# A change to a kernel

A Trainium2 kernel in Tile. Each change is traced through the code before it is run; then its result is given, and at the end why.

## The inputs

From the reference program:

~~~python
kernel_name = 'mk_prb_d1_jaxref_r4_a6d52a'
~~~

The reference program's inputs, by name, type and shape:

~~~text
L0_attn_x: float32 [1, 4096, 256]
L0_attn_Wq: float32 [256, 256]
L0_attn_bq: float32 [256]
L0_attn_Wk: float32 [256, 256]
L0_attn_bk: float32 [256]
L0_attn_Wv: float32 [256, 256]
L0_attn_bv: float32 [256]
L0_attn_Wo: float32 [256, 256]
L0_attn_bo: float32 [256]
L0_attn_gamma: float32 [256]
L0_attn_beta: float32 [256]
L0_attn_W1: float32 [256, 1024]
L0_attn_b1: float32 [1024]
L0_attn_W2: float32 [1024, 256]
L0_attn_b2: float32 [256]
L0_ffn_gate_w: float32 [8, 256]
L0_ffn_gate_b: float32 [8]
L0_ffn_up_w: float32 [8, 816, 256]
L0_ffn_up_b: float32 [8, 816]
L0_ffn_gp_w: float32 [8, 816, 256]
L0_ffn_gp_b: float32 [8, 816]
L0_ffn_down_w: float32 [8, 256, 816]
L0_ffn_down_b: float32 [8, 256]
~~~

## The kernel

This version passes the check below.

~~~python
from contextlib import ExitStack
import concourse.bass as bass
import concourse.tile as tile
from concourse import mybir
from concourse.masks import make_identity
from concourse._compat import with_exitstack
F32 = mybir.dt.float32
F16 = mybir.dt.float16
I32 = mybir.dt.int32
AF = mybir.ActivationFunctionType
ALU = mybir.AluOpType
AX = mybir.AxisListType
ET = mybir.EngineType
PSUM = bass.MemoryType.PSUM
P = 128
S = 4096
D = 256
DC = D // P
H = 8
DH = D // H
WIN = 64
F1 = 1024
FC1 = F1 // P
E = 8
FE = 816
FCE = -(-FE // P)
REM = FE % P
REM_UP = P // 2
FM = FE - REM
FCM = FM // P
NT = S // P
G = 512
NG = S // G
TG = G // P
B = 2 * P
TB = B // P
TILES = (2 * S - E) // P + E
PAIRS = 2 * S // B
SINGLES = TILES - PAIRS * TB
MOST = S // B
MAYBE_PAIRS = (PAIRS - 2, PAIRS - 1)
MAYBE_SINGLES = (0, 1, 2)
PAIR = [(u * TB, TB, u) for u in range(PAIRS)]
SINGLE = [(PAIRS * TB + k, 1, PAIRS + k) for k in range(SINGLES)]
UNITS = [u for u in PAIR if u[2] not in MAYBE_PAIRS]
for _n, _k in enumerate(k for k in range(SINGLES) if k not in MAYBE_SINGLES):
    UNITS.insert(4 * _n + 3, SINGLE[_k])
ALWAYS = len(UNITS)
MAYBE = [SINGLE[0], PAIR[PAIRS - 2], SINGLE[1], PAIR[PAIRS - 1], SINGLE[2]]
UNITS += MAYBE
BLOCKS = len(UNITS)
GW, UW, RW, BW = 0, DC * FM, 2 * DC * FM, 2 * DC * FM + DC * P
GU = BW + 2 * FCM + 1
DN = FCE * D + D
HQ = 4
AHEAD = 4
EPS = 1e-5
MASKED = -1e30
LOWEST = -3e38
@with_exitstack
def block_kernel(ctx: ExitStack, tc: tile.TileContext, a: dict, out: bass.AP):
    nc = tc.nc
    right = tc.default_side
    left = bass.opposite_side(right)
    def pool(stack, name, side=left, bufs=1, **kw):
        return stack.enter_context(
            tc.tile_pool(name=name, bufs=bufs, side=side, reuse_waits="tile", **kw)
        )
    const = pool(ctx, "const")
    small = pool(ctx, "small", bufs=3)
    wexp = pool(ctx, "wexp", bufs=2)
    dram = ctx.enter_context(tc.tile_pool(name="dram", bufs=1, space=bass.MemoryType.DRAM))
    psm = ctx.enter_context(tc.tile_pool(name="psm", bufs=7, space=PSUM))
    pso = ctx.enter_context(tc.tile_pool(name="pso", bufs=1, space=PSUM))
    xnd = dram.tile([S, D], F32, tag="xnd", name="xnd")
    x1d = dram.tile([S, D], F32, tag="x1d", name="x1d")
    done = dram.tile([TILES * P, D], F32, tag="done", name="done")
    def rows(table, at, n):
        return table[at * P : (at + n) * P, :].rearrange("(t p) d -> p t d", p=P)
    def bank(name):
        return psm.tile([P, G], F32, tag="bank", name=name)
    def halves(pb):
        return pb.rearrange("p (t n) -> p t n", t=2)
    ident = const.tile([P, P], F32, tag="ident", name="ident")
    make_identity(nc, ident)
    order = ctx.enter_context(ExitStack())
    order.enter_context(
        tc.manual_schedule(engines={ET.PE, ET.Activation, ET.DVE, ET.Pool, ET.SP})
    )
    def column(name, n, where=const):
        t = where.tile([P, n], F32, tag=name, name=name)
        nc.sync.dma_start(out=t, in_=a[name])
        return t
    def row(name, n=D, where=const):
        t = where.tile([P, n], F32, tag=name, name=name)
        nc.sync.dma_start(out=t, in_=a[name].partition_broadcast(P))
        return t
    def matrix(where, name, n, chunks):
        t = where.tile([P, chunks, n], F32, tag=name, name=name)
        nc.sync.dma_start(out=t, in_=a[name].rearrange("(c p) n -> p c n", p=P))
        return t
    slot = const.tile([P, 2, NT], I32, tag="slot", name="slot")
    share = const.tile([P, 2, NT], F32, tag="share", name="share")
    expert = const.tile([P, BLOCKS], I32, tag="expert", name="expert")
    token = const.tile([P, TILES], I32, tag="token", name="token")
    used = const.tile([P, len(MAYBE)], I32, tag="used", name="used")
    mv2 = const.tile([P, NT, 2], F32, tag="mv2", name="mv2")
    def bcast(ap, n, at):
        shape = list(ap.shape)
        shape.insert(at, n)
        return ap.unsqueeze(at).to_broadcast(shape)
    eps = const.tile([P, 1], F32, tag="eps", name="eps")
    nc.gpsimd.memset(eps, EPS)
    def root_of(mv, n, name):
        y = small.tile([P, n], F32, tag=f"y{n}", name=f"y_{name}")
        nc.scalar.activation(y, mv[:, :, 1], AF.Sqrt, bias=eps)
        return y
    def rstd_of(mv, y, n, name):
        nc.vector.reciprocal(y, y)
        yield
        t = small.tile([P, n], F32, tag=f"t{n}", name=f"t_{name}")
        nc.vector.tensor_tensor(t, y, y, ALU.mult)
        yield
        nc.vector.scalar_tensor_tensor(t, mv[:, :, 1], EPS, t, ALU.add, ALU.mult)
        yield
        nc.vector.tensor_scalar(t, t, -0.5, 1.5, ALU.mult, ALU.add)
        yield
        r = small.tile([P, n], F32, tag=f"r{n}", name=f"r_{name}")
        nc.vector.tensor_tensor(r, y, t, ALU.mult)
        yield r
    def moments(mv, x, name):
        st = small.tile([P, 6], F32, tag="st", name=f"st_{name}")
        nc.vector.bn_stats(st, x)
        nc.vector.bn_aggr(mv, st)
    def expert_of(b):
        column = UNITS[b][2]
        return expert[0:1, column : column + 1]
    def load_gu(b):
        e = nc.sync.value_load(expert_of(b), min_val=0, max_val=E - 1)
        w = wexp.tile([P, GU], F32, tag="wg", name=f"wg{b}")
        nc.sync.dma_start(
            out=w, in_=a["gate_up"][bass.ds(e, 1), :, :].rearrange("e p n -> p (e n)")
        )
        return w
    def load_down(b):
        e = nc.sync.value_load(expert_of(b), min_val=0, max_val=E - 1)
        w = wexp.tile([P, DN], F32, tag="wd", name=f"wd{b}")
        nc.sync.dma_start(out=w, in_=a["down"][bass.ds(e, 1), :, :].rearrange("e p n -> p (e n)"))
        return w
    att = ctx.enter_context(ExitStack())
    wqkv = pool(att, "wqkv", right)
    mask = wqkv.tile([P, 4, 2 * P], F32, tag="mask", name="mask")
    bqs = wqkv.tile([P, DC], F32, tag="bqs", name="bqs")
    xnT = wqkv.tile([P, DC, S + 2 * WIN], F32, tag="xnT", name="xnT")
    nc.gpsimd.memset(xnT[:, :, 0:WIN], 0.0)
    nc.gpsimd.memset(xnT[:, :, S + WIN :], 0.0)
    kv = pool(att, "kv", right)
    kts, qts, vts = {}, {}, {}
    def project(w, c, lo, n, name):
        pb = bank(f"{name}_{c}")
        for k in range(DC):
            nc.tensor.matmul(
                pb[:, 0:n],
                w[:, k, c * P : (c + 1) * P],
                xnT[:, k, lo : lo + n],
                start=(k == 0),
                stop=(k == DC - 1),
            )
        return pb
    def keys(g, c):
        list(keys_(g, c))
    def queries(g, c, early):
        list(queries_(g, c, early))
    def values(b, n, early):
        list(values_(b, n, early))
    def keys_(g, c):
        n = G if g < NG else P
        if g < NG and c == 0:
            kts[g] = kv.tile([P, DC, G + P], F32, tag="kt", name=f"kt{g}", bufs=AHEAD + 1)
        pb = project(Wk, c, g * G, n, f"k{g}")
        yield
        bias = bk[:, c : c + 1]
        if g < NG:
            nc.scalar.activation(kts[g][:, c, 0:G], pb, AF.Identity, bias=bias)
        if g > 0:
            nc.scalar.activation(kts[g - 1][:, c, G:], pb[:, 0:P], AF.Identity, bias=bias)
    def queries_(g, c, early):
        if c == 0:
            qts[g] = kv.tile([P, DC, G], F32, tag="qt", name=f"qt{g}", bufs=AHEAD)
        pb = project(Wq, c, WIN + g * G, G, f"q{g}")
        yield
        if early:
            nc.scalar.activation(
                qts[g][:, c, :],
                pb,
                AF.Identity,
                bias=bqs[:, c : c + 1],
                scale=float(DH) ** -0.5,
            )
        else:
            nc.vector.tensor_scalar(
                qts[g][:, c, :], pb, bq[:, c : c + 1], float(DH) ** -0.5, ALU.add, ALU.mult
            )
    def values_(b, n, early):
        vt = kv.tile([P, n, D], F32, tag=f"vt{n}", name=f"vt{b}", bufs=2 * AHEAD + 2 if n == 2 else 1)
        pb = halves(bank(f"v{b}"))
        for t in range(n):
            for k in range(DC):
                nc.tensor.matmul(
                    pb[:, t, :],
                    xnT[:, k, (b + t) * P : (b + t + 1) * P],
                    Wv[:, k, :],
                    start=(k == 0),
                    stop=(k == DC - 1),
                )
        for t in range(n):
            vts[b + t] = vt[:, t, :]
        yield
        if early:
            nc.scalar.copy(vt, pb[:, 0:n, :])
        else:
            nc.vector.tensor_copy(vt, pb[:, 0:n, :])
    def make_mask():
        nc.gpsimd.memset(mask, 0.0)
        for kind in range(4):
            def keep(base, step, channel, m=mask[:, kind, :]):
                nc.gpsimd.affine_select(
                    out=m,
                    in_=m,
                    compare_op=ALU.is_ge,
                    fill=MASKED,
                    base=base,
                    pattern=[[step, 2 * P]],
                    channel_multiplier=channel,
                )
            keep(0, 1, -1)
            keep(2 * WIN, -1, 1)
            if kind == 0:
                keep(-WIN, 1, 0)
            if kind == 3:
                keep(2 * P - WIN - 1, -1, 0)
    with ExitStack() as early:
        route = pool(early, "route")
        def cube(name, n=1):
            shape = [P, NT, E] if n == 1 else [P, n, NT, E]
            return route.tile(shape, F32, tag=name, name=name)
        def col(name, n=1):
            shape = [P, NT] if n == 1 else [P, n, NT]
            return route.tile(shape, F32, tag=name, name=name)
        warm = small.tile([P, 1], F32, tag="warm", name="warm")
        nc.scalar.activation(warm, eps, AF.Sqrt)
        def counted(name, pattern, base, channel, shape, dtype=F32):
            whole = route.tile([P] + shape, I32, tag=f"{name}_i", name=f"{name}_i")
            nc.gpsimd.iota(whole, pattern, base=base, channel_multiplier=channel)
            t = route.tile([P] + shape, dtype, tag=name, name=name)
            nc.gpsimd.tensor_copy(t, whole)
            return t
        idx = counted("idx", [[0, NT], [1, E]], -E, 0, [NT, E])
        PAD = NT // 2
        run = [
            route.tile([P, PAD + NT, E], F16, tag=f"run{k}", name=f"run{k}") for k in range(2)
        ]
        for k in range(2):
            nc.gpsimd.memset(run[k][:, 0:PAD, :], 0.0)
        below = route.tile([P, P], F16, tag="below", name="below")
        ones = route.tile([P, P], F16, tag="ones", name="ones")
        nc.gpsimd.memset(ones, 1.0)
        nc.gpsimd.memset(below, 1.0)
        nc.gpsimd.affine_select(
            out=below,
            in_=below,
            compare_op=ALU.is_gt,
            fill=0.0,
            base=0,
            pattern=[[1, P]],
            channel_multiplier=-1,
        )
        edge = counted("edge", [[P, 2], [B, MOST]], 0, 0, [2, MOST])
        ends = [
            route.tile([P, 2, E + E], F32, tag=f"ends{k}", name=f"ends{k}") for k in range(2)
        ]
        for k in range(2):
            nc.gpsimd.memset(ends[k][:, :, 0:E], 0.0)
        QT = NT // 2
        once = {n: counted(f"once{n}", [[1, n]], 0, 0, [n], F16) for n in (P, TILES)}
        number = counted("number", [[P, NT]], -S // 2, 1, [NT], F16)
        pair_i = route.tile([P, BLOCKS + 1], I32, tag="pair_i", name="pair_i")
        nc.gpsimd.iota(pair_i[:, 0:PAIRS], [[1, PAIRS]], base=0, channel_multiplier=0)
        nc.gpsimd.iota(
            pair_i[:, PAIRS:], [[1, (SINGLES + 1) // TB], [0, TB]], base=PAIRS, channel_multiplier=0
        )
        pair_no = route.tile([P, BLOCKS + 1], F32, tag="pair_no", name="pair_no")
        nc.gpsimd.tensor_copy(pair_no, pair_i)
        single_no = counted("single_no", [[-1, SINGLES]], SINGLES - 1, 0, [SINGLES])
        reach = route.tile([P, 2, len(MAYBE)], F32, tag="reach", name="reach")
        for n, (first, tiles, _) in enumerate(MAYBE):
            nc.gpsimd.memset(reach[:, 0, n : n + 1], float(first))
            nc.gpsimd.memset(reach[:, 1, n : n + 1], float(TILES - (first + tiles - 1)))
        lg = cube("lg")
        with ExitStack() as ln:
            xin = pool(ln, "xin", bufs=4)
            mvs, xs, xns, roots, scales = {}, {}, {}, {}, {}
            def load(g):
                xs[g] = xin.tile([P, TG, D], F32, tag="x", name=f"x{g}")
                nc.sync.dma_start(out=xs[g], in_=rows(a["x"], g * TG, TG))
            def scaling(g):
                r = None
                for r in rstd_of(mvs[g], roots[g], TG, f"a{g}"):
                    yield
                shift = small.tile([P, TG], F32, tag="shift", name=f"shift{g}")
                nc.vector.scalar_tensor_tensor(
                    shift, mvs[g][:, :, 0], -1.0, r, ALU.mult, ALU.mult
                )
                scales[g] = (r, shift)
            def stats(g):
                pieces = scaling(g - 1) if g > 0 else iter(())
                if g < NG:
                    mvs[g] = small.tile([P, TG, 2], F32, tag="mv", name=f"mv{g}")
                    sts = small.tile([P, TG, 6], F32, tag="sts", name=f"sts{g}")
                    for t in range(TG):
                        nc.vector.bn_stats(sts[:, t, :], xs[g][:, t, :])
                        if t > 0:
                            if t > 1:
                                next(pieces, None)
                            nc.vector.bn_aggr(mvs[g][:, t - 1, :], sts[:, t - 1, :])
                            next(pieces, None)
                    nc.vector.bn_aggr(mvs[g][:, TG - 1, :], sts[:, TG - 1, :])
                list(pieces)
            def root(g):
                roots[g] = root_of(mvs[g], TG, f"a{g}")
            def normal(g):
                r, shift = scales[g]
                xns[g] = xin.tile([P, TG, D], F32, tag="xn", name=f"xn{g}", bufs=3)
                mine = 0 if 0 < g < NG - 1 else 2
                for t in range(TG):
                    to, x, scale, add = (
                        xns[g][:, t, :],
                        xs[g][:, t, :],
                        r[:, t : t + 1],
                        shift[:, t : t + 1],
                    )
                    if t >= mine:
                        nc.gpsimd.tensor_scalar(to, x, scale, add, ALU.mult, ALU.add)
                    else:
                        nc.scalar.activation(to, x, AF.Identity, bias=add, scale=scale)
            def turn(g):
                for c in range(DC):
                    pt = bank(f"ptx{g}_{c}")
                    for t in range(TG):
                        nc.tensor.transpose(
                            pt[:, t * P : (t + 1) * P], xns[g][:, t, c * P : (c + 1) * P], ident
                        )
                    to = xnT[:, c, WIN + g * G : WIN + (g + 1) * G]
                    if c > 0 and g == NG - 1:
                        nc.vector.tensor_copy(to, pt)
                    else:
                        nc.scalar.copy(to, pt)
                nc.sync.dma_start(out=rows(xnd, g * TG, TG), in_=xns[g])
            pls = {}
            def logits(g):
                pls[g] = pl = bank(f"pl{g}")
                n = P // TG
                for c in range(DC):
                    for t in range(TG):
                        lo = WIN + g * G + t * P
                        nc.tensor.matmul(
                            pl[t * n : (t + 1) * n, 0:P],
                            gate_w[:, c, :],
                            xnT[:, c, lo : lo + P],
                            start=(c == 0),
                            stop=(c == DC - 1),
                        )
                lt = route.tile([P, P], F32, tag="lt", name=f"lt{g}", bufs=2)
                return lt
            def logits_by_token(g, lt):
                nc.tensor.transpose(pls[g][:, P : 2 * P], lt, ident)
            def add_bias(g):
                pl = pls.pop(g)
                nc.vector.tensor_tensor(
                    lg[:, g * TG : (g + 1) * TG, :],
                    pl[:, P : 2 * P].rearrange("p (t n) -> p t n", t=TG)[:, :, 0:E],
                    bcast(gate_b, TG, 1),
                    ALU.add,
                )
            def work():
                for g in range(AHEAD + 1):
                    for c in range(DC):
                        yield keys_(g, c)
                    if g == AHEAD:
                        break
                    for c in range(DC):
                        yield queries_(g, c, True)
                    if g == 0:
                        list(values_(0, 1, True))
                    for t in range(1, TG, 2):
                        yield values_(g * TG + t, 2, True)
            def deal(n):
                for _ in range(n):
                    list(next(todo))
            todo = work()
            lts = {}
            for g in range(4):
                load(g)
                if g == 0:
                    gate_w = matrix(const, "gate_w", P // TG, DC)
                    gate_b = row("gate_b", E)
                elif g == 1:
                    Wk, bk = matrix(wqkv, "Wk", D, DC), column("bk", DC)
                elif g == 2:
                    Wq, bq = matrix(wqkv, "Wq", D, DC), column("bq", DC)
            Wv, Wo = matrix(wqkv, "Wv", D, DC), matrix(wqkv, "Wo", D, DC)
            bv, bo = column("bv", DC, wqkv), row("bo", where=wqkv)
            copies = iter(())
            for g in range(NG + 3):
                if g <= NG:
                    stats(g)
                if g < NG:
                    root(g)
                if g > 2:
                    lt = lts.pop(g - 3)
                    if g - 3 < NG - 1:
                        nc.scalar.copy(lt, pls[g - 3][:, 0:P])
                    else:
                        nc.vector.tensor_copy(lt, pls[g - 3][:, 0:P])
                    list(copies)
                if 1 < g <= NG + 1:
                    turn(g - 2)
                if 0 < g <= NG:
                    normal(g - 1)
                    if g + 3 < NG:
                        load(g + 3)
                if g == 2:
                    nc.vector.tensor_scalar(bqs, bq, float(DH) ** -0.5, None, ALU.mult)
                if g > 2:
                    logits_by_token(g - 3, lt)
                if g > 3:
                    add_bias(g - 4)
                if 1 < g < NG:
                    copies = next(todo)
                    next(copies)
                if 1 < g <= NG + 1:
                    lts[g - 2] = logits(g - 2)
            deal(1)
            add_bias(NG - 1)
        onehot = pool(early, "onehot", bufs=2)
        def repeated(n):
            t = onehot.tile([P, n, QT], F16, tag=f"all{n}", name=f"all{n}", bufs=1)
            nc.gpsimd.tensor_copy(t, bcast(once[n], QT, 2))
            return t
        row_of, col_of = repeated(P), repeated(TILES)
        make_mask()
        def wide(t):
            return bcast(t, E, 2)
        hots = route.tile([P, 2, NT, E], F16, tag="hots", name="hots")
        def largest(k, values):
            most = col(f"most{k}")
            nc.vector.tensor_reduce(most, values, AX.X, ALU.max)
            equal = cube("equal")
            nc.vector.tensor_tensor(equal, values, wide(most), ALU.is_equal)
            nc.vector.tensor_tensor(equal, equal, idx, ALU.mult)
            first = col("first")
            nc.vector.tensor_reduce(first, equal, AX.X, ALU.min)
            nc.vector.tensor_tensor(hots[:, k], idx, wide(first), ALU.is_equal)
            return most
        m1 = largest(0, lg)
        rest = cube("rest")
        nc.vector.scalar_tensor_tensor(rest, hots[:, 0], LOWEST, lg, ALU.mult, ALU.add)
        largest(1, rest)
        both = run[0][:, PAD:, :]
        nc.vector.tensor_tensor(both, hots[:, 0], hots[:, 1], ALU.add)
        step, at = 1, 0
        while step < NT:
            nc.vector.tensor_tensor(
                run[1 - at][:, PAD:, :],
                run[at][:, PAD:, :],
                run[at][:, PAD - step : PAD + NT - step, :],
                ALU.add,
            )
            step, at = 2 * step, 1 - at
        upto = run[at]
        deal(4)
        count = bank("count")
        for k, m in enumerate((below, ones)):
            nc.tensor.matmul(
                count[:, k * E : (k + 1) * E], m, upto[:, PAD + NT - 1, :], start=True, stop=True
            )
        place = cube("place")
        nc.vector.tensor_tensor(place, hots[:, 0], hots[:, 1], ALU.add)
        nc.vector.tensor_tensor(place, upto[:, PAD:, :], place, ALU.subtract)
        sc = cube("sc")
        nc.vector.tensor_tensor(sc, lg, wide(m1), ALU.subtract)
        nc.scalar.activation(sc, sc, AF.Exp)
        counts = route.tile([P, 2, E], F32, tag="counts", name="counts")
        nc.vector.tensor_copy(counts, count[:, 0 : 2 * E].rearrange("p (k e) -> p k e", k=2))
        more = route.tile([P, 2, E, MOST], F32, tag="more", name="more")
        for k in range(2):
            nc.vector.tensor_tensor(
                more[:, k], bcast(counts[:, 1, :], MOST, 2), bcast(edge[:, k, :], E, 1), ALU.is_gt
            )
        nc.vector.tensor_reduce(ends[0][:, :, E:], more, AX.X, ALU.add)
        odd = route.tile([P, E], F32, tag="odd", name="odd")
        nc.vector.scalar_tensor_tensor(
            odd, ends[0][:, 1, E:], float(B), counts[:, 0, :], ALU.mult, ALU.subtract
        )
        step, at = 1, 0
        while step < E:
            nc.vector.tensor_tensor(
                ends[1 - at][:, :, E:],
                ends[at][:, :, E:],
                ends[at][:, :, E - step : 2 * E - step],
                ALU.add,
            )
            step, at = 2 * step, 1 - at
        pairs_before, pairs_to = (ends[at][:, 1, lo : lo + E] for lo in (E - 1, E))
        odds = route.tile([P, E + 1], F32, tag="odds", name="odds")
        nc.vector.tensor_tensor(
            odds, ends[at][:, 0, E - 1 :], ends[at][:, 1, E - 1 :], ALU.subtract
        )
        late = cube("late")
        nc.vector.tensor_tensor(late, place, bcast(odd, NT, 1), ALU.is_ge)
        base = route.tile([P, E], F32, tag="base", name="base")
        nc.vector.scalar_tensor_tensor(
            base, pairs_before, float(B), counts[:, 0, :], ALU.mult, ALU.add
        )
        jump = route.tile([P, E], F32, tag="jump", name="jump")
        nc.vector.tensor_scalar(
            jump, pairs_to, -float(B), float((TILES - 1) * P), ALU.mult, ALU.add
        )
        nc.vector.scalar_tensor_tensor(jump, odds[:, 0:E], -float(P), jump, ALU.mult, ALU.add)
        nc.vector.tensor_tensor(place, place, bcast(base, NT, 1), ALU.add)
        nc.vector.tensor_tensor(late, late, bcast(jump, NT, 1), ALU.mult)
        nc.vector.tensor_tensor(place, place, late, ALU.add)
        at_k = cube("at", 2)
        nc.vector.tensor_tensor(at_k, hots, bcast(place, 2, 1), ALU.mult)
        slot_f = col("slot_f", 2)
        nc.vector.tensor_reduce(slot_f, at_k, AX.X, ALU.add)
        nc.vector.tensor_copy(slot, slot_f)
        part = route.tile([P, 2, 2, NT], I32, tag="part", name="part")
        nc.vector.tensor_scalar(part[:, 0], slot, P - 1, None, ALU.bitwise_and)
        nc.vector.tensor_scalar(part[:, 1], slot, 7, None, ALU.arith_shift_right)
        part_f = route.tile([P, 2, 2, NT], F16, tag="part_f", name="part_f")
        nc.vector.tensor_copy(part_f, part)
        deal(5)
        found = bank("found")
        def ended(name, numbers, n, ends_at):
            t = route.tile([P, n, E - 1], F32, tag=name, name=name)
            nc.vector.tensor_tensor(
                t, bcast(numbers, E - 1, 2), bcast(ends_at, n, 1), ALU.is_ge
            )
            return t
        def experts():
            expert_f = route.tile([P, BLOCKS], F32, tag="expert_f", name="expert_f")
            of_odd = route.tile([P, SINGLES], F32, tag="of_odd", name="of_odd")
            paired = route.tile([P, SINGLES], F32, tag="paired", name="paired")
            pe = ended("pair_e", pair_no[:, 0:BLOCKS], BLOCKS, pairs_to[:, 0 : E - 1])
            oe = ended("odd_e", single_no, SINGLES, odds[:, 1:E])
            nc.vector.tensor_tensor(
                paired,
                pair_no[:, PAIRS:BLOCKS],
                pairs_to[:, E - 1 :].to_broadcast([P, SINGLES]),
                ALU.is_lt,
            )
            yield
            single_e = expert_f[:, PAIRS:]
            nc.vector.tensor_reduce(expert_f, pe, AX.X, ALU.add)
            nc.vector.tensor_reduce(of_odd, oe, AX.X, ALU.add)
            yield
            nc.vector.tensor_tensor(single_e, single_e, of_odd, ALU.subtract)
            yield
            nc.vector.tensor_tensor(single_e, single_e, paired, ALU.mult)
            yield
            nc.vector.tensor_tensor(single_e, single_e, of_odd, ALU.add)
            yield
            nc.vector.tensor_copy(expert, expert_f)
            gus[0], downs[0], gus[1] = load_gu(0), load_down(0), load_gu(1)
        gus, downs = {}, {}
        table = experts()
        for n in range(4):
            k, q = n // 2, slice(n % 2 * QT, (n % 2 + 1) * QT)
            in_row = onehot.tile([P, P, QT], F16, tag="in_row", name=f"in_row{n}")
            nc.vector.tensor_tensor(
                in_row, row_of, bcast(part_f[:, 0, k, q], P, 1), ALU.is_equal
            )
            next(table, None)
            in_col = onehot.tile([P, TILES, QT], F16, tag="in_col", name=f"in_col{n}")
            nc.vector.tensor_tensor(
                in_col, col_of, bcast(part_f[:, 1, k, q], TILES, 1), ALU.is_equal
            )
            next(table, None)
            nc.vector.tensor_tensor(in_col, in_col, bcast(number[:, q], TILES, 1), ALU.mult)
            for i in range(QT):
                nc.tensor.matmul(
                    found[:, 0:TILES],
                    in_row[:, :, i],
                    in_col[:, :, i],
                    start=(n == 0 and i == 0),
                    stop=(n == 3 and i == QT - 1),
                )
            if n < 3:
                deal(1)
        z = col("z")
        nc.vector.tensor_reduce(z, sc, AX.X, ALU.add)
        nc.vector.reciprocal(z, z)
        nc.vector.tensor_tensor(sc, sc, wide(z), ALU.mult)
        of_k = cube("of", 2)
        nc.vector.tensor_tensor(of_k, hots, bcast(sc, 2, 1), ALU.mult)
        nc.vector.tensor_scalar(token, found[:, 0:TILES], float(S // 2), None, ALU.add)
        for made in todo:
            list(made)
        paired_tiles = route.tile([P, 1], F32, tag="paired_tiles", name="paired_tiles")
        nc.vector.tensor_scalar(paired_tiles, pairs_to[:, E - 1 :], float(TB), None, ALU.mult)
        taken = route.tile([P, 2, len(MAYBE)], F32, tag="taken", name="taken")
        for k, there in enumerate((paired_tiles, odds[:, E:])):
            nc.vector.tensor_tensor(
                taken[:, k],
                reach[:, k],
                there.to_broadcast([P, len(MAYBE)]),
                ALU.is_le if k else ALU.is_lt,
            )
        nc.vector.tensor_tensor(used, taken[:, 0], taken[:, 1], ALU.max)
        nc.vector.tensor_reduce(share, of_k, AX.X, ALU.add)
        tot = col("tot")
        nc.vector.tensor_tensor(tot, share[:, 0, :], share[:, 1, :], ALU.add)
        nc.vector.tensor_scalar(tot, tot, 1e-20, None, ALU.add)
        nc.vector.reciprocal(tot, tot)
        nc.vector.tensor_tensor(share, share, bcast(tot, 2, 1), ALU.mult)
    he = pool(ctx, "he", bufs=2)
    sp = pool(att, "sp", right, bufs=2)
    def gather(b):
        x = he.tile([P, TB, D], F32, tag="xs", name=f"xs{b}", bufs=3)
        at, n, _ = UNITS[b]
        for t in range(n):
            i = at + t
            nc.gpsimd.indirect_dma_start(
                out=x[:, t, :],
                out_offset=None,
                in_=xnd,
                in_offset=bass.IndirectOffsetOnAxis(ap=token[:, i : i + 1], axis=0),
            )
        return x
    def turned(b, x):
        pt = halves(bank(f"pts{b}"))
        n = UNITS[b][1]
        for c in range(DC):
            for t in range(n):
                nc.tensor.transpose(
                    pt[:, c, t * P : (t + 1) * P], x[:, t, c * P : (c + 1) * P], ident
                )
        xT = he.tile([P, DC, B], F32, tag="xsT", name=f"xsT{b}")
        copy = nc.vector.tensor_copy if b else nc.scalar.copy
        copy(xT[:, :, 0 : n * P], pt[:, :, 0 : n * P])
        return xT[:, :, 0 : n * P]
    def chunk_of(f, w, xT, hT, pb, gs):
        for k, at in enumerate((GW, UW)):
            for c in range(DC):
                lo = at + c * FM + f * P
                nc.tensor.matmul(
                    pb[:, k, :],
                    w[:, lo : lo + P],
                    xT[:, c, :],
                    start=(c == 0),
                    stop=(c == DC - 1),
                )
        gb, ub = BW + f, BW + FCM + f
        nc.scalar.activation(gs, pb[:, 0, :], AF.Identity, bias=w[:, gb : gb + 1])
        nc.vector.scalar_tensor_tensor(
            hT[:, f, :], pb[:, 1, :], w[:, ub : ub + 1], gs, ALU.add, ALU.mult
        )
    def rest_of(w, xT, hT, pb, gs):
        for c in range(DC):
            lo = RW + c * P
            nc.tensor.matmul(
                pb[:, 0, :], w[:, lo : lo + P], xT[:, c, :], start=(c == 0), stop=(c == DC - 1)
            )
        g, u, at = slice(0, REM), slice(REM_UP, REM_UP + REM), BW + 2 * FCM
        nc.scalar.activation(gs[u, :], pb[g, 0, :], AF.Identity, bias=w[g, at : at + 1])
        nc.vector.scalar_tensor_tensor(
            hT[u, FCM, :], pb[u, 0, :], w[u, at : at + 1], gs[u, :], ALU.add, ALU.mult
        )
    def glu(b, f, w, xT, hT):
        n = UNITS[b][1] * P
        pb = halves(bank(f"gu{b}_{f}"))[:, :, 0:n]
        gs = he.tile([P, B], F32, tag="gs", name=f"gs{b}_{f}", bufs=3)[:, 0:n]
        chunk_of(f, w, xT, hT, pb, gs)
    def glu_rest(b, w, xT, hT):
        n = UNITS[b][1] * P
        pb = halves(bank(f"gr{b}"))[:, :, 0:n]
        gs = he.tile([P, B], F32, tag="gs", name=f"gr{b}", bufs=3)[:, 0:n]
        rest_of(w, xT, hT, pb, gs)
    def silu(hT, lo, hi, on=slice(0, P)):
        nc.scalar.activation(hT[on, lo:hi, :], hT[on, lo:hi, :], AF.Silu)
    def results(pd, n, w, hT, order):
        for t in range(n):
            for k, f in enumerate(order):
                nc.tensor.matmul(
                    pd[:, t, :],
                    hT[:, f, t * P : (t + 1) * P],
                    w[:, f * D : (f + 1) * D],
                    start=(k == 0),
                    stop=(k == FCE - 1),
                )
    def down(b, w, hT):
        at, n, _ = UNITS[b]
        pd = halves(bank(f"pe{b}"))[:, 0:n, :]
        results(pd, n, w, hT, range(FCE))
        y = he.tile([P, TB, D], F32, tag="y", name=f"y{b}")[:, 0:n, :]
        nc.vector.tensor_tensor(y, pd, bcast(w[:, FCE * D :], n, 1), ALU.add)
        nc.sync.dma_start(out=rows(done, at, n), in_=y)
    def whole(b, w, wd, xT, hT, banks, gss, y):
        at, n, _ = UNITS[b]
        n_in = n * P
        for k, f in enumerate([FCM] + list(range(FCM))):
            pb = halves(banks[k % 3])[:, :, 0:n_in]
            gs = gss[k % 3][:, 0:n_in]
            if f == FCM:
                rest_of(w, xT, hT, pb, gs)
            else:
                chunk_of(f, w, xT, hT, pb, gs)
            if f == FCM:
                silu(hT, FCM, FCE, slice(REM_UP, REM_UP + REM))
            elif f % 2:
                silu(hT, f - 1, f + 1)
        pd = halves(banks[3])[:, 0:n, :]
        results(pd, n, wd, hT, [FCM] + list(range(FCM)))
        nc.vector.tensor_tensor(y[:, 0:n, :], pd, bcast(wd[:, FCE * D :], n, 1), ALU.add)
        nc.sync.dma_start(out=rows(done, at, n), in_=y[:, 0:n, :])
    def scores(i, hq):
        g = i // TG
        ps = [halves(bank(f"ps{i}_{hq}_{hh}")) for hh in range(HQ)]
        for j in range(2):
            lo = (i + j) % TG * P
            for hh in range(HQ):
                r = slice(hh * DH, (hh + 1) * DH)
                nc.tensor.matmul(
                    ps[hh][:, j, :],
                    qts[g][r, hq, lo : lo + P],
                    kts[g][r, hq, lo : lo + 2 * P],
                    start=True,
                    stop=True,
                )
        kind = 0 if i == 0 else 2 if i == NT - 2 else 1
        pr = sp.tile([P, HQ, 2, 2 * P], F32, tag="pr", name=f"pr{i}_{hq}", bufs=1)
        nm = sp.tile([P, 2, HQ], F32, tag="nm", name=f"nm{i}_{hq}")
        sums = sp.tile([P, 2, HQ], F32, tag="sums", name=f"sums{i}_{hq}")
        for hh in range(HQ):
            for j in range(2):
                nc.vector.tensor_tensor_reduce(
                    out=pr[:, hh, j, :],
                    in0=ps[hh][:, j, :],
                    in1=mask[:, kind + j, :],
                    scale=-1.0,
                    scalar=-LOWEST,
                    op0=ALU.add,
                    op1=ALU.min,
                    accum_out=nm[:, j, hh : hh + 1],
                )
        return pr, nm, sums
    def exps(pr, nm, sums, lo, hi):
        for n in range(lo, hi):
            hh, j = n // 2, n % 2
            nc.scalar.activation(
                pr[:, hh, j, :],
                pr[:, hh, j, :],
                AF.Exp,
                bias=nm[:, j, hh : hh + 1],
                scale=-1.0,
                accum_out=sums[:, j, hh : hh + 1],
            )
    def scale(i, hq, pr, sums):
        rec = sp.tile([P, 2, HQ], F32, tag="rec", name=f"rec{i}_{hq}")
        nc.vector.reciprocal(rec, sums)
        for j in range(2):
            for hh in range(HQ):
                nc.vector.tensor_scalar(
                    pr[:, hh, j, :], pr[:, hh, j, :], rec[:, j, hh : hh + 1], None, ALU.mult
                )
    def flip(i, hq, j, pr):
        prT = []
        for k in range(2):
            pb = bank(f"pT{i}_{hq}_{j}{k}")
            for hh in range(HQ):
                nc.tensor.transpose(
                    pb[:, hh * P : (hh + 1) * P], pr[:, hh, j, k * P : (k + 1) * P], ident
                )
            t = sp.tile([P, G], F32, tag="prT", name=f"prT{i}_{hq}_{j}{k}", bufs=4)
            if k:
                nc.vector.tensor_copy(t, pb)
            else:
                nc.scalar.copy(t, pb)
            prT.append(t)
        return prT
    def weigh(i, hq, j, prT, po):
        for k in range(2):
            for hh in range(HQ):
                h = hq * HQ + hh
                nc.tensor.matmul(
                    po[hh * DH : (hh + 1) * DH, j, hq, :],
                    vts[i + j + k][:, h * DH : (h + 1) * DH],
                    prT[k][:, hh * P : (hh + 1) * P],
                    start=(k == 0),
                    stop=(k == 1),
                )
    def outputs(i, j, po):
        oT = sp.tile([P, DC, P], F32, tag="oT", name=f"oT{i + j}")
        for c in range(DC):
            nc.scalar.activation(
                oT[:, c, :], po[:, j, c, :], AF.Identity, bias=bv[:, c : c + 1]
            )
        return oT
    def residual(i):
        res = sp.tile([P, 2, D], F32, tag="res", name=f"res{i}")
        nc.sync.dma_start(out=res, in_=rows(xnd, i, 2))
        nc.gpsimd.tensor_tensor(res, res, bcast(bo, 2, 1), ALU.add)
        return res
    def closing(i, oTs, res):
        pw = halves(bank(f"wo{i}"))
        for j in range(2):
            for c in range(DC):
                nc.tensor.matmul(
                    pw[:, j, :], oTs[j][:, c, :], Wo[:, c, :], start=(c == 0), stop=(c == DC - 1)
                )
        nc.vector.tensor_tensor(res, pw, res, ALU.add)
        for j in range(2):
            moments(mv2[:, i + j, :], res[:, j, :], f"b{i + j}")
        nc.sync.dma_start(out=rows(x1d, i, 2), in_=res)
    def second_norm(g):
        acc = accp.tile([P, TG, D], F32, tag="acc", name=f"acc{g}")
        nc.sync.dma_start(out=acc, in_=rows(a["x"], g * TG, TG))
        nc.gpsimd.tensor_tensor(acc, acc, bcast(b2, TG, 1), ALU.add)
        x2 = accp.tile([P, TG, D], F32, tag="x2", name=f"x2_{g}", bufs=2)
        nc.sync.dma_start(out=x2, in_=rows(x1d, g * TG, TG))
        for t in range(TG):
            i = g * TG + t
            nc.vector.tensor_scalar(
                x2[:, t, :],
                x2[:, t, :],
                mv2[:, i, 0:1],
                r2[:, i : i + 1],
                ALU.subtract,
                ALU.mult,
            )
        nc.vector.tensor_tensor(x2, x2, bcast(gamma, TG, 1), ALU.mult)
        nc.gpsimd.tensor_tensor(x2, x2, bcast(beta, TG, 1), ALU.add)
        nc.gpsimd.tensor_tensor(acc, acc, x2, ALU.add)
        return acc, x2
    def turned2(g, x2):
        x2T = hf.tile([P, DC, G], F32, tag="x2T", name=f"x2T{g}")
        for c in range(DC):
            pt = bank(f"pt2_{g}_{c}")
            for t in range(TG):
                nc.tensor.transpose(
                    pt[:, t * P : (t + 1) * P], x2[:, t, c * P : (c + 1) * P], ident
                )
            nc.vector.tensor_copy(x2T[:, c, :], pt)
        return x2T
    def hidden(g, x2T):
        hT = hf.tile([P, FC1, G], F32, tag="hf", name=f"hf{g}")
        for f in range(FC1):
            ph = bank(f"ph{g}_{f}")
            for c in range(DC):
                nc.tensor.matmul(
                    ph,
                    W1[:, c, f * P : (f + 1) * P],
                    x2T[:, c, :],
                    start=(c == 0),
                    stop=(c == DC - 1),
                )
            nc.scalar.activation(hT[:, f, :], ph, AF.Gelu, bias=b1[:, f : f + 1])
        return hT
    def picked(g):
        ys = []
        for i in range(g * TG, (g + 1) * TG):
            for k in range(2):
                y = got.tile([P, D], F32, tag="got", name=f"got{i}_{k}")
                nc.gpsimd.indirect_dma_start(
                    out=y,
                    out_offset=None,
                    in_=done,
                    in_offset=bass.IndirectOffsetOnAxis(ap=slot[:, k, i : i + 1], axis=0),
                )
                ys.append(y)
        return ys
    def combined(g, acc, ys):
        for n, y in enumerate(ys):
            t, k = n // 2, n % 2
            i = g * TG + t
            nc.vector.scalar_tensor_tensor(
                acc[:, t, :], y, share[:, k, i : i + 1], acc[:, t, :], ALU.mult, ALU.add
            )
    def second(g, acc, hT):
        for t in range(0, TG, 2):
            pd = halves(bank(f"pd{g}_{t}"))
            for u in range(2):
                for f in range(FC1):
                    nc.tensor.matmul(
                        pd[:, u, :],
                        hT[:, f, (t + u) * P : (t + u + 1) * P],
                        W2[:, f, :],
                        start=(f == 0),
                        stop=(f == FC1 - 1),
                    )
            nc.vector.tensor_tensor(acc[:, t : t + 2, :], pd, acc[:, t : t + 2, :], ALU.add)
            yield t
    def store(g, t, n, acc):
        nc.sync.dma_start(out=rows(out, g * TG + t, n), in_=acc[:, t : t + n, :])
    xs = {b: gather(b) for b in range(2)}
    hTs = [he.tile([P, FCE, B], F32, tag=f"hT{k}", name=f"hT{k}", bufs=1) for k in range(2)]
    for k in range(2):
        nc.gpsimd.memset(hTs[k][:, FCM, :], 0.0)
    bounds = [u[0] for u in MAYBE] + [u[0] + u[1] for u in MAYBE]
    lo, n = min(bounds), max(bounds) - min(bounds)
    nc.sync.dma_start(out=rows(done, lo, n), in_=bcast(hTs[0][:, FCM, :], n, 1))
    res = {0: residual(0)}
    xT = {}
    pos, oTs = {}, {}
    x2s = {}
    STEPS = NT
    flags = []
    for b in range(ALWAYS):
        i, hq = b // 2 * 2, b % 2
        attends = b < STEPS
        hT = hTs[b % 2][:, :, 0 : UNITS[b][1] * P]
        def chunk(f):
            glu(b, f, gus[b], xT[b], hT)
        if b + 2 < BLOCKS:
            xs[b + 2] = gather(b + 2)
        if attends:
            pr, nm, sums = scores(i, hq)
        if b == 0:
            xT[0] = turned(0, xs.pop(0))
        if attends:
            exps(pr, nm, sums, 0, 3)
        chunk(0)
        if attends:
            exps(pr, nm, sums, 3, 6)
        chunk(1)
        if attends:
            exps(pr, nm, sums, 6, 8)
        if hq == 0 and i - 2 in res:
            closing(i - 2, oTs.pop(i - 2), res.pop(i - 2))
            if i < STEPS:
                res[i] = residual(i)
        if attends:
            scale(i, hq, pr, sums)
        if b == STEPS:
            att.close()
            wf = pool(ctx, "wf", right)
            hf = pool(ctx, "hf", right, bufs=2)
            accp = pool(ctx, "accp", right, bufs=4)
            got = pool(ctx, "got", right, bufs=8)
            W1, W2 = matrix(wf, "W1", F1, DC), matrix(wf, "W2", D, FC1)
            b1 = column("b1", FC1, wf)
            gamma, beta, b2 = (row(n, D, wf) for n in ("gamma", "beta", "b2"))
        if b == STEPS + 1:
            *_, r2 = rstd_of(mv2, root_of(mv2, NT, "b"), NT, "b")
            x2s[0] = second_norm(0)
        if b > 0:
            down(b - 1, downs.pop(b - 1), hTs[(b - 1) % 2])
        if b + 1 < BLOCKS:
            downs[b + 1] = load_down(b + 1)
            xT[b + 1] = turned(b + 1, xs.pop(b + 1))
        g = b // TG
        if attends and g + AHEAD <= NG:
            ahead = g + AHEAD
            if b % TG == 0 and g > 0:
                for c in range(DC):
                    keys(ahead, c)
            elif ahead < NG and b % TG == 1:
                values(ahead * TG + 1, 2, False)
            elif ahead < NG and b % TG == 2:
                values(ahead * TG + 3, 2, False)
            elif ahead < NG and b % TG == 3:
                for c in range(DC):
                    queries(ahead, c, False)
        chunk(2)
        if attends:
            if hq == 0:
                pos[i] = pso.tile([P, 2, DC, P], F32, tag="po", name=f"po{i}")
            prT0 = flip(i, hq, 0, pr)
        chunk(3)
        silu(hT, 0, 2)
        if attends:
            prT1 = flip(i, hq, 1, pr)
        chunk(4)
        n = b - (ALWAYS - len(MAYBE))
        if n >= 0:
            flags.append(nc.values_load(used[0:1, n : n + 1], min_val=0, max_val=1))
        chunk(5)
        silu(hT, 2, 4)
        glu_rest(b, gus[b], xT[b], hT)
        silu(hT, 4, FCM)
        silu(hT, FCM, FCE, slice(REM_UP, REM_UP + REM))
        if attends:
            for j, prT in enumerate((prT0, prT1)):
                weigh(i, hq, j, prT, pos[i])
            if hq == 1:
                oTs[i] = [outputs(i, j, pos[i]) for j in range(2)]
        if b + 2 < BLOCKS:
            gus[b + 2] = load_gu(b + 2)
    down(ALWAYS - 1, downs.pop(ALWAYS - 1), hTs[(ALWAYS - 1) % 2])
    for b in range(ALWAYS, BLOCKS):
        n = UNITS[b][1]
        if b + 1 < BLOCKS:
            downs[b + 1] = load_down(b + 1)
        if b + 2 < BLOCKS:
            xs[b + 2] = gather(b + 2)
        if b + 1 < BLOCKS:
            xT[b + 1] = turned(b + 1, xs.pop(b + 1))
        if b == STEPS + 4:
            x2s[1] = second_norm(1)
        banks = [bank(f"whole{b}_{k}") for k in range(4)]
        gss = [he.tile([P, B], F32, tag="gs", name=f"gs{b}_{k}", bufs=3) for k in range(3)]
        y = he.tile([P, TB, D], F32, tag="y", name=f"y{b}")
        with tc.If(flags[b - ALWAYS] > 0):
            whole(b, gus[b], downs[b], xT[b], hTs[b % 2][:, :, 0 : n * P], banks, gss, y)
        if b + 2 < BLOCKS:
            gus[b + 2] = load_gu(b + 2)
    x2T = turned2(0, x2s[0][1])
    before = None
    for g in range(NG):
        hT = hidden(g, x2T)
        if g + 1 < NG:
            x2T = turned2(g + 1, x2s[g + 1][1])
        if g + 2 < NG:
            x2s[g + 2] = second_norm(g + 2)
        if g > 0:
            acc = x2s.pop(g - 1)[0]
            list(second(g - 1, acc, before))
            combined(g - 1, acc, ys)
            store(g - 1, 0, TG, acc)
        before = hT
        ys = picked(g)
    acc = x2s.pop(NG - 1)[0]
    combined(NG - 1, acc, ys)
    for t in second(NG - 1, acc, before):
        store(NG - 1, t, 2, acc)
def kernel(**inputs):
    import numpy as np
    import concourse.bacc as bacc
    from concourse.bass_utils import run_bass_kernel_spmd
    v = {k.replace("L0_attn_", "").replace("L0_ffn_", ""): np.asarray(x) for k, x in inputs.items()}
    def chunks(b, n):
        b = b.reshape(-1, n)
        b = np.pad(b, ((0, 0), (0, -n % P)))
        return b.reshape(-1, P).T
    def rows(m, n):
        m = np.pad(m, ((0, 0), (0, -m.shape[1] % P), (0, 0)))
        return m.reshape(E, -1, P, n).transpose(0, 2, 1, 3).reshape(E, P, -1)
    def rest(up, gate):
        m = np.zeros((E, P, up.shape[-1]), np.float32)
        m[:, REM_UP : REM_UP + REM] = up[:, FM:]
        if gate is not None:
            m[:, :REM] = gate[:, FM:]
        return m
    gate_up = np.concatenate(
        [
            rows(v["gp_w"][:, :FM].transpose(0, 2, 1), FM),
            rows(v["up_w"][:, :FM].transpose(0, 2, 1), FM),
            rows(rest(v["up_w"], v["gp_w"]).transpose(0, 2, 1), P),
            rows(v["gp_b"][:, :FM, None], 1),
            rows(v["up_b"][:, :FM, None], 1),
            rest(v["up_b"][:, :, None], v["gp_b"][:, :, None]),
        ],
        axis=2,
    )
    down = v["down_w"].transpose(0, 2, 1)
    down = np.concatenate(
        [
            rows(down[:, :FM], D),
            rest(down, None),
            np.broadcast_to(v["down_b"][:, None, :], (E, P, D)),
        ],
        axis=2,
    )
    laid = {
        "x": v["x"].reshape(S, D),
        "Wq": v["Wq"],
        "Wk": v["Wk"],
        "Wv": v["Wv"],
        "Wo": v["Wo"],
        "W1": v["W1"],
        "W2": v["W2"],
        "bq": chunks(v["bq"], D),
        "bk": chunks(v["bk"], D),
        "bv": chunks(v["bv"], D),
        "bo": v["bo"],
        "gamma": v["gamma"],
        "beta": v["beta"],
        "b1": chunks(v["b1"], F1),
        "b2": v["b2"],
        "gate_w": np.pad(v["gate_w"].T, ((0, 0), (0, P // TG - E))),
        "gate_b": v["gate_b"],
        "gate_up": gate_up,
        "down": down,
    }
    nc = bacc.Bacc("TRN2", target_bir_lowering=False, num_devices=1)
    arrays, args = {}, {}
    for name, x in laid.items():
        x = np.ascontiguousarray(x)
        arrays[f"in_{name}"] = x
        args[name] = nc.dram_tensor(
            f"in_{name}", x.shape, mybir.dt.from_np(x.dtype), kind="ExternalInput"
        ).ap()
    out = nc.dram_tensor("out_0", (S, D), F32, kind="ExternalOutput").ap()
    with tile.TileContext(nc) as tc:
        block_kernel(tc, args, out)
    r = run_bass_kernel_spmd(nc, [arrays], core_ids=[0])
    return r.results[0]["out_0"].reshape(1, S, D)
~~~

## The check

Each version is built for the chip and then run in the instruction-level simulator with its race detector on. The run must end, and the outputs must be finite and agree with the reference within bounds. A version can fail by a data race, a semaphore race, a deadlock, NaN or inf, wrong values, a read of memory that it has not written, or a refusal by the build. The simulator fills memory that was never written with NaN and refuses most reads of bytes that still belong to an earlier tile. Tile gives a tile its slot at its first write; tiles of one tag take their slots in the order in which the code first writes them, while other ready work may be reordered; a deadlock over slots is found when the kernel is built. The race detector takes semaphore waits and drains, with what follows from them, as order. Queue order serves between TensorE's matmuls and transposes, except in the row-tile case below; on another engine it does not order a compute instruction's write after an earlier compute instruction's read, whatever the distance. It also counts as data races, when nothing orders them, two engines on one PSUM bank and 32-partition quadrant, reads included; two matmuls from different row tiles of one tiling mode into one bank and quadrant; and two Pool instructions in which different Q7 cores both read or both write the same 16 partitions, the cores being counted from each operand's start partition. A wait on an engine's compute instruction covers its earlier compute instructions. Most reads of SBUF or PSUM bytes last written under another tensor's name are refused, padding included.

## Change 1, to the kernel above

~~~diff
--- before.py
+++ after.py
@@ -707,7 +707,7 @@
         nc.vector.tensor_tensor(y, pd, bcast(w[:, FCE * D :], n, 1), ALU.add)
         nc.sync.dma_start(out=rows(done, at, n), in_=y)
     def whole(b, w, wd, xT, hT, banks, gss, y):
-        at, n, _ = UNITS[b]
+        _, n, _ = UNITS[b]
         n_in = n * P
         for k, f in enumerate([FCM] + list(range(FCM))):
             pb = halves(banks[k % 3])[:, :, 0:n_in]
@@ -723,7 +723,6 @@
         pd = halves(banks[3])[:, 0:n, :]
         results(pd, n, wd, hT, [FCM] + list(range(FCM)))
         nc.vector.tensor_tensor(y[:, 0:n, :], pd, bcast(wd[:, FCE * D :], n, 1), ALU.add)
-        nc.sync.dma_start(out=rows(done, at, n), in_=y[:, 0:n, :])
     def scores(i, hq):
         g = i // TG
         ps = [halves(bank(f"ps{i}_{hq}_{hh}")) for hh in range(HQ)]
@@ -907,15 +906,22 @@
     hTs = [he.tile([P, FCE, B], F32, tag=f"hT{k}", name=f"hT{k}", bufs=1) for k in range(2)]
     for k in range(2):
         nc.gpsimd.memset(hTs[k][:, FCM, :], 0.0)
-    bounds = [u[0] for u in MAYBE] + [u[0] + u[1] for u in MAYBE]
-    lo, n = min(bounds), max(bounds) - min(bounds)
-    nc.sync.dma_start(out=rows(done, lo, n), in_=bcast(hTs[0][:, FCM, :], n, 1))
     res = {0: residual(0)}
     xT = {}
     pos, oTs = {}, {}
     x2s = {}
     STEPS = NT
-    flags = []
+    flags = {}
+    def load_unit(b, gate_up, down_too):
+        if b >= BLOCKS:
+            return
+        with ExitStack() as where:
+            if b in flags:
+                where.enter_context(tc.If(flags[b] > 0))
+            if gate_up:
+                gus[b] = load_gu(b)
+            if down_too:
+                downs[b] = load_down(b)
     for b in range(ALWAYS):
         i, hq = b // 2 * 2, b % 2
         attends = b < STEPS
@@ -956,8 +962,8 @@
             x2s[0] = second_norm(0)
         if b > 0:
             down(b - 1, downs.pop(b - 1), hTs[(b - 1) % 2])
+        load_unit(b + 1, False, True)
         if b + 1 < BLOCKS:
-            downs[b + 1] = load_down(b + 1)
             xT[b + 1] = turned(b + 1, xs.pop(b + 1))
         g = b // TG
         if attends and g + AHEAD <= NG:
@@ -984,7 +990,7 @@
         chunk(4)
         n = b - (ALWAYS - len(MAYBE))
         if n >= 0:
-            flags.append(nc.values_load(used[0:1, n : n + 1], min_val=0, max_val=1))
+            flags[ALWAYS + n] = nc.values_load(used[0:1, n : n + 1], min_val=0, max_val=1)
         chunk(5)
         silu(hT, 2, 4)
         glu_rest(b, gus[b], xT[b], hT)
@@ -995,26 +1001,23 @@
                 weigh(i, hq, j, prT, pos[i])
             if hq == 1:
                 oTs[i] = [outputs(i, j, pos[i]) for j in range(2)]
-        if b + 2 < BLOCKS:
-            gus[b + 2] = load_gu(b + 2)
+        load_unit(b + 2, True, False)
     down(ALWAYS - 1, downs.pop(ALWAYS - 1), hTs[(ALWAYS - 1) % 2])
+    load_unit(ALWAYS + 1, False, True)
     for b in range(ALWAYS, BLOCKS):
-        n = UNITS[b][1]
-        if b + 1 < BLOCKS:
-            downs[b + 1] = load_down(b + 1)
+        at, n, _ = UNITS[b]
         if b + 2 < BLOCKS:
             xs[b + 2] = gather(b + 2)
         if b + 1 < BLOCKS:
             xT[b + 1] = turned(b + 1, xs.pop(b + 1))
-        if b == STEPS + 4:
-            x2s[1] = second_norm(1)
         banks = [bank(f"whole{b}_{k}") for k in range(4)]
         gss = [he.tile([P, B], F32, tag="gs", name=f"gs{b}_{k}", bufs=3) for k in range(3)]
         y = he.tile([P, TB, D], F32, tag="y", name=f"y{b}")
-        with tc.If(flags[b - ALWAYS] > 0):
+        with tc.If(flags[b] > 0):
             whole(b, gus[b], downs[b], xT[b], hTs[b % 2][:, :, 0 : n * P], banks, gss, y)
-        if b + 2 < BLOCKS:
-            gus[b + 2] = load_gu(b + 2)
+        load_unit(b + 2, True, True)
+        nc.sync.dma_start(out=rows(done, at, n), in_=y[:, 0:n, :])
+    x2s[1] = second_norm(1)
     x2T = turned2(0, x2s[0][1])
     before = None
     for g in range(NG):
~~~

### Trace

1. The diff in order:
   - `whole`: `at` becomes `_`, and the closing `nc.sync.dma_start(out=rows(done, at, n), ...)` leaves the function.
   - Before the loops: the zero fill of the MAYBE rows of `done` from `hTs[0]` is gone.
   - `flags` becomes a dict. New `load_unit` wraps `load_gu`/`load_down` in `tc.If(flags[b] > 0)` when the unit has a flag (tags `wg`, `wd`, 2 slots each).
   - Main loop: the down load, the flag load and the gate_up load go through the new names.
   - After the main loop: `load_unit(ALWAYS + 1, False, True)`.
   - Tail loop: `second_norm(1)` moves behind the loop, `load_unit(b + 2, True, True)` follows the If, and the store of `y` to `done` now stands outside the If.

2. Constants. `TILES` = (8192 - 8)//128 + 8 = 63 + 8 = 71. `PAIRS` = 32, `SINGLES` = 7. The always list has 30 pairs and 4 singles, so `ALWAYS` = 34 and `BLOCKS` = 39. `MAYBE`, as (first tile, tiles): (64,1), (60,2), (65,1), (62,2), (66,1), which are units 34 to 38.

3. Does a flag exist before each `load_unit` looks it up? At b = 29..33, `n` = 0..4 fills `flags[34]`..`flags[38]`. At b = 32 the call `load_unit(34, True, False)` finds `flags[34]`, set at b = 29. At b = 33, `load_unit(34, False, True)` runs in mid-body, and `load_unit(35, True, False)` finds `flags[35]`, set at b = 30. Units up to 33 have no flag and load unconditionally, as they must. This closes.

4. Are weights loaded for each unit whose `whole` runs? Unit 34: gu at b = 32, down at b = 33. Unit 35: gu at b = 33, down by the call after the main loop. Unit 36: both after `whole(34)`. Unit 37: both after `whole(35)`. Unit 38: both after `whole(36)`. Calls with 39 and 40 return early. The load and `whole` test the same `flags[b]`, so a weight tile is read only when it was loaded. `expert_of(b)` is read by SP inside the If, from `expert`, which is written once in `experts()`.

5. Slots of `wd`: do three live tiles collide? `downs[34]` is first written in iteration 33, after `down(32)` has used `downs[32]`. `downs[35]` comes after `down(33)`. `downs[36]` comes after `whole(34)` in code order. Two slots suffice. `wg`: `gus[35]` follows `glu_rest(33, ...)`, and `gus[36]` follows `whole(34)`. No cycle arises.

6. `second_norm(1)` moved: `x2s[1]` is first used in `turned2(g + 1, ...)` at g = 0, after its new place. `accp` has 4 `acc` slots and 2 `x2` slots, and groups 0 and 1 fit them. `r2` was made at b = 33. `r2` has the tag `r32`, which only this call uses, and it is still live, since `second_norm` reads it. This closes.

7. The removed zero fill: do `picked` gathers meet unwritten `done` rows? The stores for units 34..38 now run in every case and cover tiles 60..66, which is the range of the old fill (lo = 60, n = 7). Row coverage is therefore kept, provided the source `y` has contents. That moves the question to `y`.

8. Who writes `y` for units 34..38? The only write is in `whole`: `nc.vector.tensor_tensor(y[:, 0:n, :], pd, ...)`. `whole` runs only under `with tc.If(flags[b] > 0)`. The new read `nc.sync.dma_start(out=rows(done, at, n), in_=y[:, 0:n, :])` stands outside. No memset of `y` precedes it. With a false flag the DMA reads a tile that nothing wrote under its name.

9. What are the bytes then? Tag `y` in `he` has 2 slots, passed in turn: `y32`, `y33` from `down`, then `y34` in the slot of `y32`, `y35` in the slot of `y33`. With flag 34 false, `y34` [128, 2, 256] still holds bytes written as `y32`. They are finite numbers, so no NaN is expected, but they belong to an earlier tile, and the check refuses such a read. Where the last writer was a single unit, the second half of the slot may be older still; the refusal comes either way.

10. Are those stale values otherwise harmful? A false unit owns no token slot, so `picked` would not fetch its rows. Wrong values are not the first effect; the refused read is.

11. Can a flag be false? `used` is the max of `reach[:, 0] < 2*pairs` and `reach[:, 1] <= odds`. `more[:, 1]` counts j with count > 128 + 256j, and `more[:, 0]` counts j with count > 256j. So an expert owns `pairs` double tiles and at most one odd tile. Total tiles T = 2*pairs + odds, the sum of ceil(count/128), is between 64 and 71. Unit 34 (tile 64) needs 64 < 2*pairs, so pairs ≥ 33, or 71 - 64 = 7 ≤ odds. Unit 36 (tile 65) needs pairs ≥ 33 or odds ≥ 6. Unit 38 (tile 66) needs pairs ≥ 34 or odds ≥ 5.

12. A middle case: eight experts with about half a tile of padding each give T near 68, with about 4 odd tiles and 32 pairs. Then 2*pairs = 64: 64 < 64 is false and 7 ≤ 4 is false, so unit 34 is skipped. Unit 36 is skipped as well (6 ≤ 4 false), and unit 38 (5 ≤ 4 false). Units 35 and 37 run: 60 < 64 and 62 < 64. All five flags are true only with pairs ≥ 34, or with T = 71. T = 71 needs 71*128 - 8192 = 896 rows of padding out of at most 8*127 = 1016. Pairs ≥ 34 needs nearly every expert without an odd tile. Both are rare for drawn inputs; the exact counts are not printed.

13. Is the new store otherwise ordered? It depends on the conditional VectorE write when that runs, and Tile schedules the If as a unit. `y` is SBUF and `done` is DRAM, which is legal for a DMA. Nothing else fails earlier: the conditional weight loads are read only under the same flag.

14. Weighing: the one fault is the unconditional read of `y` behind a conditional writer. It does not depend on the schedule, only on at least one of five flags being false, which the arithmetic makes very likely. The forecast is a refused read of a tile that still holds an earlier tile's data, at the first skipped unit.

Verdict before the run: it reads memory that it has not written, or goes out of bounds (chance of passing: 4 in 100).

### Result

The version read memory that it had not written, or went out of bounds.

~~~text
RuntimeError: Attempt to read data for sbuf tensor y34_8183 (id: 965) accessed memory that's potentially conflicting with
  - y32_8047 (line 706, id: 949)
~~~

## Trying a fix

Steps 8 and 9 found it: the refused read is of `y34_8183` (id 965), and the conflicting bytes belong to `y32_8047` (id 949, line 706). A repair must fill `y[:, 0:n, :]` outside the If, before `whole`, for all five MAYBE units.

~~~diff
--- before.py
+++ after.py
@@ -1014,4 +1014,5 @@
         gss = [he.tile([P, B], F32, tag="gs", name=f"gs{b}_{k}", bufs=3) for k in range(3)]
         y = he.tile([P, TB, D], F32, tag="y", name=f"y{b}")
+        nc.vector.memset(y[:, 0:n, :], 0.0)
         with tc.If(flags[b] > 0):
             whole(b, gus[b], downs[b], xT[b], hTs[b % 2][:, :, 0 : n * P], banks, gss, y)
~~~

The memset covers exactly what the store reads, so a skipped unit stores zeros and a taken one its results. It takes slots in the old order: `y36` waits only for the store of `y34`, already issued on SP. No space is added. What remains is a second fault that the refusal hid, in the weight tiles first written inside one If and read inside another, or in the moved `second_norm(1)`. The trace found none there, so passing is likely. Chance of passing: 86 in 100.

The patched version passed the check.

The passing run confirms the cause and clears the forecast's remaining risks: the weight tiles passed between Ifs and the moved `second_norm(1)` gave no error. The patched version was not run on a chip. The patch cures the fault, since the store has a written source on both paths. It adds a VectorE memset of the stored slice for each MAYBE unit, of which a taken unit has no need. The word "must" before the run was too strong: putting the store back inside the `If` and restoring the zero fill would also remove the read.

## Why change 1 failed

The rule comes from the stated check: most reads of bytes last written under another tile's name are refused, and this store's is one of them. Before the change the store of `y` stood in `whole`, under the same flag as its writer, and the zero fill from `hTs[0]` supplied the rows of skipped units.

By the code a chip would probably give the same output (not run). The DMA would copy leftover bytes into `done` rows of a unit with no tokens, and `picked` gathers only rows named by `slot`. Only the checker objects.

The trace in hindsight. The forecast before the first run was right, by the right cause. Steps 8 and 9 decided it, and both hold.

Step 12 is false in "All five flags are true only with pairs ≥ 34, or with T = 71". With 31 pairs and 8 odd tiles T is 70, and all five hold: 60 < 62 for unit 35, 8 ≤ 8 for unit 37, and 7, 6 and 5 ≤ 8 for units 34, 36 and 38. Its "nearly every expert without an odd tile" is also too strong: 34 pairs leave room for 3 odd tiles at T = 71, so five of the eight experts without one suffice. The conclusion survives.

Step 12 rested on a guess about the drawn counts. The failing run settles that flag 34 was 0: had `whole` run, it would have written exactly the slice that the store reads. The patched version passed with one unconditional write of that slice added.

To carry over. When a store is moved out of a runtime `If`, check that the bytes it reads are also written on the path that skips the block, by a writer outside the `If` or in its `Else`. The path that skips the block otherwise reads whatever the slot holds, such as an earlier tile's bytes or memory that was never written.
